# A change to a kernel

A Trainium2 kernel in raw Bass. Each change is traced through the code before it is run; then its result is given, and at the end why.

## The inputs

From the reference program:

~~~python
kernel_name = 'mk_gnn_preln_d4_gnn_r8_0593c1'
~~~

The reference program's inputs, by name, type and shape:

~~~text
x: float32 [6250, 128]
src: int32 [106250]
dst: int32 [106250]
edge_attr_128: float32 [106250, 128]
node_type_3: int32 [6250]
L0_gnn_global_context: float32 [64]
L0_gnn_Wk: float32 [3, 128, 128]
L0_gnn_Wq: float32 [3, 128, 128]
L0_gnn_Wv: float32 [3, 128, 128]
L0_gnn_rel_att: float32 [8, 16, 16]
L0_gnn_rel_msg: float32 [8, 16, 16]
L0_gnn_rel_pri: float32 [8]
L0_gnn_Wa: float32 [3, 128, 128]
L0_gnn_skip: float32 [3]
L0_gnn_ln_g: float32 [128]
L0_gnn_ln_b: float32 [128]
L0_gnn_film_w: float32 [64, 256]
L0_gnn_film_b: float32 [256]
L2_gnn_W_root: float32 [128, 128]
L2_gnn_b_root: float32 [128]
L2_gnn_W_msg: float32 [128, 128]
L2_gnn_W_src: float32 [128, 128]
L2_gnn_W_dst: float32 [128, 128]
L2_gnn_W_edge: float32 [128, 128]
L3_gnn_W_l: float32 [128, 128]
L3_gnn_b_l: float32 [128]
L3_gnn_W_r: float32 [128, 128]
L3_gnn_gamma: float32 [128]
L3_gnn_beta: float32 [128]
~~~

## The kernel

This version passes the check below. Parts that the changes do not touch are left out, as marked.

~~~python
import numpy as np
import concourse.bass as bass
from concourse import mybir
from contextlib import ExitStack
F32 = mybir.dt.float32
BF16 = mybir.dt.bfloat16
I32 = mybir.dt.int32
ALU = mybir.AluOpType
ACT = mybir.ActivationFunctionType
AX = mybir.AxisListType
P = 128
D = 128
HEADS = 8
# ... lines 14 to 18 left out
QUAD = 4
RING = 4
# ... lines 21 to 26 stand in the diff
NEG = -1e30
PAD_NODE = 1 << 20
SHARED_FROM = 14
SHARED_ADD = 2
def shared_due(i):
    return QUAD * (SHARED_FROM + SHARED_ADD + i)
# ... lines 33 to 55 left out
        self.whole_iters = -(-self.whole_live // UNROLL)
        ends = [max(self.blocks + -(-(whole - self.blocks) * (b + 1) // rest), shared_due(b)) for b in range(rest)] + [max(whole, shared_due(rest))]
        self.whole_turns = 1 + max(-(-e // GROUP) + rest - b for b, e in enumerate(ends))
def wait(eng, sem, value):
    if isinstance(value, int) and value <= 0:
        return
    eng.wait_ge(sem, value)
def build(nc, sz, a):
    NB, NS, T = sz.blocks, sz.slots, sz.tiles
    NQ, PARTS = sz.quads, sz.parts
    LIVE = sz.live
    ctx = ExitStack()
    with ctx:
# ... lines 69 to 85 left out
        H = sb("H", [P, NS, D])
# ... lines 87 to 89 left out
        ACCR = sb("ACCR", [P, max(NS * 2 * D, accw + 4 * sz.span + (PARTS + 4) * HEADS * (GROUP + 2) + 4)])
        FLG = sb("FLG", [P, max(PARTS * fw // 2, 2 * QUAD * 2 * D + T + 2 * P, 3 * T)])
        MV = sb("MV", [P, RING, QUAD, D])
        G = sb("G", [P, RING * QUAD * 2 * D])
        SCR = sb("SCR", [P, 3072])
        S = sb("S", [P, RING, QUAD, P])
        ST = sb("ST", [P, 2, QUAD, P])
# ... lines 97 to 114 left out
        acc0 = ACCR[:, 0:accw].rearrange("p (b d) -> p b d", d=D + HEADS + 1)
        acc2 = ACCR[:, 0:NS * 2 * D].rearrange("p (b d) -> p b d", d=2 * D)
        acc3 = acc2[:, :, 0:D]
# ... lines 118 to 134 left out
        WTURNS = FLG[0:1, home:home + P].bitcast(I32)
        SHARED = FLG[0:1, home + P:home + P + 3 * NB].bitcast(I32).rearrange("o (k b) -> o k b", k=3)
        FARTHER = FLG[:, home + P + 3 * NB:home + P + 4 * NB]
# ... lines 138 to 141 left out
        RELALL = MV[:, :, :, :].rearrange("p r j d -> p (r j d)")[:, T:2 * T]
        RHS = FLG[:, 0:2 * QUAD * 2 * D].rearrange("p (r j d) -> p r j d", r=2, j=QUAD)
        G2 = G[:, :].rearrange("p (r j d) -> p r j d", r=RING, j=QUAD)
# ... lines 145 to 151 stand in the diff
        CARRIES = PB[3][:, 3 * P:3 * P + 2]
        BREAKS = PSA[:, :, :, :].rearrange("p r j d -> p (r j d)")[0:1, 0:PARTS * P]
        IOTAP = PB[0][:, 0:P]
        dve_done = sem("dve_done")
        consts = sem("consts")
        def edge_sems(n):
            s = {"onehot_ready": sem(f"onehot_ready_{n}")} if n != "scores" else {}
            if n != "scores":
                s |= {k: sem(f"{k}_{n}") for k in ("agg_done", "rows_added")}
            if n != "messages":
                s["gathered"] = [sem(f"gathered{r}_{n}") for r in range(DEEP if n in ("degree", "mean") else RING)]
# ... lines 163 to 165 left out
        def at(i, u, d, ring=RING):
            v = u + d
            i = i + v // UNROLL if v // UNROLL else i
            v %= UNROLL
            return i * UNROLL + v, v % ring, i * (UNROLL // ring) + v // ring, v
# ... lines 171 to 182 left out
        def steps(eng, fn, trailing, iters=sz.iters):
            for i in range(iters):
                for u in range(UNROLL):
                    fn(i, u)
            for v in range(trailing):
                fn(iters + v // UNROLL, v % UNROLL)
        LAG = sz.part_iters + 1
# ... lines 190 to 195 left out
        def layer0_steps(eng, fn, hook=None):
            last = sz.iters + LAG
            at_edge = {0, 1, sz.iters, LAG - 1, LAG, last - 1, last} | set(hooks) | set(range(sz.iters - sz.part_iters, sz.iters))
            i = 0
            while i <= last:
                if i in hooks and hook:
                    hook(hooks.index(i))
                on = (i <= sz.iters, i >= LAG)
# ... lines 204 to 225 left out
        TURNS_ALL = sz.turns
        per_iter = UNROLL // QUAD
        WTURNS_ALL, WLIVE = sz.whole_turns, sz.whole_live
        def turn_at(i, u, d, turns=TURNS_ALL):
            v = u - d
            i = i + v // UNROLL if v // UNROLL else i
            v %= UNROLL
            if v % QUAD != 1:
                return None
            t, r = i * per_iter + v // QUAD, (v // QUAD) % 2
            return (t, r) if not isinstance(t, int) or 0 <= t < turns else None
# ... lines 237 to 243 stand in the diff
            return q - d - SHARED_FROM if 0 <= q - d - SHARED_FROM < NB else None
        def shared_added_by(q):
            return min(max(q - SHARED_FROM - SHARED_ADD + 1, 0), NB)
        def tiles_by(t, more):
            return min(t * GROUP + more, LIVE * QUAD) if isinstance(t, int) else t * GROUP + more
        def after(d):
            return QUAD * (TURNS_ALL - 1) + 2 + d - NQ
        HIST_STEPS = LIVE // 2
        OUT_KNOWN = HIST_STEPS + BEHIND
        FIRST = max(2 * TURNS_ALL, OUT_KNOWN + 1 + OUT_KNOWN % 2)
# ... lines 254 to 259 left out
        def early_steps(eng, fn, last):
            calm = HIST_STEPS // UNROLL
            first = FIRST // UNROLL + 3
# ... lines 263 to 291 left out
        def bc(ap, shape, dim):
            return ap.unsqueeze(dim).to_broadcast(shape)
# ... lines 294 to 332 left out
        table_out = sem("table_out")
# ... lines 334 to 338 left out
        NE = NB + 1
# ... lines 340 to 343 left out
        NC = sz.cols
# ... lines 345 to 367 left out
        ON_ACT = (NS, NS * 3 // 5, NS * 21 // 50)
# ... lines 369 to 400 left out
        order, step_b, when, due, seen = (cut(NE) for _ in range(5))
# ... lines 402 to 445 left out
        WHOLEP = PB[3][:, :]
        SHAREDP = [PB[2 + r][:, 0:P] for r in range(2)]
        SAGEP = [PB[1][:, P * (2 + r):P * (3 + r)] for r in range(2)]
        SHAREDH = ST[:, :, :, :].rearrange("p r j e -> p (r j) e").rearrange("p (r k) e -> p r k e", k=2)
        RANK_FROM, RANK_SPREAD, RANK_READ = 20, 11, 14
        LATE_FROM, WHOLE_KNOWN_AT, WHOLE_STORED_AT = 6 * UNROLL - RANK_READ, 32, 36
        CAST_AT, TURN_FROM, PUT_FROM = 20, 24, 27
        SOME = [(0, 0, 4), (0, 4, NC), (1, 0, 4), (1, 4, NC)]
        PRJ = G[:, 2048:4096]
        MB = PRJ[:, 0:2 * WK].rearrange("p (r t d) -> p r t d", r=2, t=3)
        HT = PRJ[:, 2 * WK:4 * WK].rearrange("p (r t d) -> p r t d", r=2, t=3)
# ... lines 457 to 464 left out
        TILE_ROWS = PSA[:, :, :, :].rearrange("p r j d -> p (r j d)").rearrange("p (k e) -> p k e", k=2)
# ... lines 466 to 472 left out
        def pe_proj(pe, n):
            s, (ni, w, cols) = proj[n], proj_w[n]
            pe.wait_ge(s["inputs"], 1)
            def step(b, r):
                if n == 0 and isinstance(b, int) and b == PLAN_TURNED:
                    pe.wait_ge(planned, TILES_KNOWN)
                    for c in range(NC):
                        for k, f in enumerate((RELF, SRCF)):
                            last = nc.tensor.transpose(TILE_ROWS[:, k, c * P:(c + 1) * P], f[:, c, :], ident[:, :])
# ... lines 482 to 489 left out
                if has_block(b):
                    pe.wait_ge(s["placed"], b + 1)
                    wait(pe, s["copied"], b - 1)
                    for t in range(ni):
                        last = nc.tensor.transpose(PB[r][:, t * P:(t + 1) * P], MB[:, r, t, :], ident[:, :])
                    last.then_inc(s["turned"], 1)
                m = b - 1
                if has_block(m):
                    pe.wait_ge(s["copied"], m + 1)
                    wait(pe, s["evacuated"], m - 1)
                    for t in range(ni):
                        last = nc.tensor.matmul(PB[2 + (1 - r)][:, 0:cols], HT[:, 1 - r, t, :], w(t),
# ... lines 502 to 504 left out
        def act_proj(act, n, ahead=None):
            s, (ni, w, cols) = proj[n], proj_w[n]
            def step(b, r):
# ... lines 508 to 519 left out
        def dve_proj(dve, n, plan=None):
# ... lines 521 to 524 left out
            def step(b, r):
# ... lines 526 to 548 left out
                if has_block(m):
                    dve.wait_ge(s["multiplied"], m + 1)
                    ps = PB[2 + rm]
# ... lines 552 to 562 left out
                    copy(STG[:, rm, :], ps[:, 0:2 * D]).then_inc(s["evacuated"], 1)
            pairs(dve, step, 2 if n == 0 else 4, PLAN_LEAD if n == 0 else 2)
            dve.wait_ge(s["evacuated"], NS)
        def sp_tiles(sp, k):
# ... lines 567 to 569 left out
            rows = slice(k * GROUP, (k + 1) * GROUP)
            sp.dma_start(flagd.rearrange("t (c k) e -> k t c e", k=ROWS_OF)[k], STARTS[rows, :, :]).then_inc(tiles_stored, 16)
            sp.dma_start(reld.rearrange("(c h t g) e -> h g t c e", h=PER_COL, t=GROUP, g=sz.chunk)[k // sz.chunk, k % sz.chunk],
                         RELB[rows, :, :]).then_inc(tiles_stored, 16)
        def sp_proj(sp, n):
            s = proj[n]
            def step(b, r):
# ... lines 577 to 588 left out
        ps = [edge_sems(n) for n in names]
        scored = {k: sem(k + "_scores") for k in ("far_known", "st_made", "q_spread", "multiplied", "reduced", "grp_turned", "grp_copied")}
        row_loaded = [sem(f"row_loaded{r}_scores") for r in range(RING)]
        mv_stored = [sem(f"mv_stored{r}") for r in range(RING)]
        mv_loaded = [sem(f"mv_loaded{r}") for r in range(RING)]
# ... lines 594 to 597 left out
        ea_loaded = [sem(f"ea_loaded{r}") for r in range(RING)]
# ... lines 599 to 607 left out
        SAGE_STEPS, SAGE_BIASED, SAGE_SPREAD, SAGE_FACTORS, SAGE_SCALED = 7, 1, 3, 5, 7
        rows_read = {0: scored["multiplied"], 2: ps[2]["agg_done"], 3: gated["multiplied"], 4: ps[4]["agg_done"]}
        PROD = SCR[:, 0:1024].rearrange("p (r j d) -> p r j d", r=2, j=QUAD)
        ABUF = SCR[:, 1024:1280].rearrange("p (r c) -> p r c", r=2)
        WMW = D + HEADS + 1
# ... lines 613 to 620 stand in the diff
        HC = LIVE * QUAD
        LO = FLG[:, 0:HC // 2].bitcast(BF16)
        HI = FLG[:, HC // 2:HC].bitcast(BF16)
        SRCPM = FLG[:, HC:2 * HC].bitcast(I32)
        SRCTMP = FLG[:, 2 * HC:3 * HC].bitcast(I32)
        RELROW = SCR[:, 0:512].bitcast(BF16).rearrange("p (r e) -> p r e", r=2)
        EA = SCR[:, 1024:3072].rearrange("p (r j e) -> p r j e", r=RING, j=QUAD)
        MEANS = SCR[:, 0:4 * D].rearrange("p (r k d) -> p r k d", r=2, k=2)
        TURNED = SCR[:, 4 * D:8 * D].rearrange("p (r k d) -> p r k d", r=2, k=2)
        YB = SCR[:, 8 * D:10 * D].rearrange("p (r d) -> p r d", r=2)
        eps_col, minus_p = small[:, 14:15], small[:, 15:16]
        TS = MASK[:, :, :].rearrange("p b t -> p (b t)")[:, 0:32].rearrange("p (r k) -> p r k", r=2)
# ... lines 633 to 638 stand in the diff
                skip_runtime_bounds_check_because=reg_note)
            return values
# ... lines 641 to 657 left out
        def whole_rows(q, j):
            k = q * QUAD + j
            return QT[:, k, :] if k < NB else G1[:, q % DEEP, j, :]
        def pool_gathers(pool, n, rows, table):
            s = ps[n]
            ring = len(s["gathered"])
            for q in range(NQ if n == 0 else LIVE):
                slot, turn = q % ring, q // ring
                if n == 0 and all(position(k) >= LIVE * QUAD for k in range(q * QUAD, q * QUAD + QUAD)):
                    continue
                if turn:
                    pool.wait_ge(rows_read[n], q - ring + 1)
                    if n == 0:
                        pool.wait_ge(mv_stored[slot], turn * 16)
# ... lines 672 to 680 left out
        def _(pool):
# ... lines 682 to 701 left out
            with nc.allow_non_contiguous_dma(reason="single flags"):
                for h in range(HEADS):
                    nc.gpsimd.dma_start(flags[h:P:HEADS, :, 0:sz.span], starts).then_inc(flags_in, 16)
                    nc.gpsimd.dma_start(flags[h:P - HEADS:HEADS, :, sz.span:sz.span + 1], starts[1:GROUP, :, 0:1]).then_inc(flags_in, 16)
# ... lines 706 to 712 left out
            pool.wait_ge(ps[1]["rows_added"], T)
            nc.gpsimd.tensor_copy(SCR[:, 0:T].rearrange("p (m t g) -> p m t g", m=PARTS, t=GROUP), ordered(REL[:, :])).then_inc(reordered, 1)
            pool.wait_ge(reordered, 1)
            nc.gpsimd.tensor_copy(REL[:, :], SCR[:, 0:T]).then_inc(reordered, 1)
# ... lines 717 to 722 left out
            pool.wait_ge(table_out, 48)
# ... lines 724 to 750 left out
        def sp_edge_rows(sp):
            def step(i, u):
                q, slot, turn, v = at(i, u, 0)
# ... lines 754 to 777 left out
        def sp_layer0(sp):
# ... lines 779 to 783 left out
            def step(i, u, scores, messages):
                q, slot, _, _ = at(i, u, EARLY)
                if scores and valid(q):
                    row(q, slot)
                q, slot, turn, _ = at(i - LAG, u, 0)
                if messages and valid(q):
                    if q >= NQ - 2 * RING:
                        sp.wait_ge(mv_stored[slot], (turn + 1) * 16)
                    wait(sp, weighted["weighted"], q - RING + 1)
                    sp.dma_start(MV[:, slot, :, :].rearrange("p j d -> p (j d)"),
                                 mvd[bass.ds(q, 1), :, :].rearrange("o p f -> (o p) f")).then_inc(mv_loaded[slot], 16)
                q, slot, turn, _ = at(i, u, 0)
                if scores and valid(q):
                    sp.wait_ge(s["gathered"][slot], gathered_by(q, slot, turn))
# ... lines 798 to 812 left out
        def _(sp):
# ... lines 814 to 836 left out
            sp.wait_ge(ps[1]["rows_added"], T)
            with nc.allow_non_contiguous_dma(reason="single words"):
                for m in range(PARTS):
                    run = slice(m * GROUP * sz.chunk, (m + 1) * GROUP * sz.chunk)
                    sp.dma_start(BROW[:, run].rearrange("o (t g) -> o t g", t=GROUP),
                                 metad[0:1, run].rearrange("o (g t) -> o t g", t=GROUP)).then_inc(rows_in, 16)
# ... lines 843 to 846 left out
            for some in (slice(0, half_act), slice(ON_ACT[2], NS), slice(half_act, ON_ACT[2])):
# ... lines 848 to 851 left out
                sp.dma_start(table[:, some, :], H[:, some, :]).then_inc(table_out, 16)
# ... lines 853 to 856 left out
            with nc.allow_non_contiguous_dma(reason="single words"):
                for m in range(PARTS):
                    run = slice(m * GROUP * sz.chunk, (m + 1) * GROUP * sz.chunk)
                    sp.dma_start(SROW[:, run].rearrange("o (t g) -> o t g", t=GROUP),
                                 metad[1:2, run].rearrange("o (g t) -> o t g", t=GROUP)).then_inc(srow_in, 16)
# ... lines 862 to 865 left out
            for k, name in enumerate(("w_l", "w_r")):
                sp.dma_start(W[:, k * D:(k + 1) * D], a[name]).then_inc(w_next, 16)
            for k, name in enumerate(("b_l", "gamma", "beta")):
# ... lines 869 to 871 left out
            sp_results(sp)
# ... lines 873 to 885 stand in the diff
                wait(pe, sage["sage_copied"], t)
                if t:
                    pe.wait_ge(sage["dve_step"], (t - 1) * SAGE_STEPS + SAGE_BIASED)
# ... lines 889 to 895 stand in the diff
                nc.tensor.matmul(SAGEP[r], TURNED[:, r, 0, :], W[:, 0:D], start=True, stop=False)
                nc.tensor.matmul(SAGEP[r], TURNED[:, r, 1, :], W[:, D:2 * D], start=False, stop=True
                                 ).then_inc(sage["sage_multiplied"], 1)
        def pe_mean(pe):
            def step(i, u):
                q, slot, turn, v = at(i, u, 0)
                pe_sage(pe, i, u)
                if q < WLIVE:
# ... lines 904 to 910 stand in the diff
                    head, tail = shared(pe, 1, n), shared(pe, 2, n)
                    pe.wait_ge(shared_ready, n + 1)
                    for k, where in enumerate((head, tail)):
# ... lines 914 to 920 stand in the diff
                q, slot, turn, v = at(i, u, 0)
                now = early_turn(i, u, 3, hist)
                if now:
# ... lines 924 to 926 left out
                    nc.tensor.transpose(PB[1][:, r * P:(r + 1) * P], HN[:, r, :], ident[:, :]).then_inc(t_["turned"], 1)
                now = early_turn(i, u, 4, hist)
                if now:
# ... lines 930 to 932 left out
                    own = PB[2 + r][:, 3 * D:4 * D]
                    nc.tensor.matmul(PB[2 + r][:, :], HNT[:, r, :], W[:, 0:4 * D], start=True, stop=False, skip_group_check=True)
# ... lines 935 to 939 left out
                if hist:
                    pe.wait_ge(hist_ready, q + 1)
                    for k in range(2):
# ... lines 943 to 949 stand in the diff
                    pe.wait_ge(planned, WINDOWS_CAST + len(SOME))
                some = (q - TURN_FROM) // QUAD
                if q == TURN_FROM + some * QUAD and 0 <= some < len(SOME):
                    pe.wait_ge(planned, WINDOWS_CAST)
                    pe.wait_ge(planned, WINDOWS_CAST + some)
                    k, first, end = SOME[some]
                    for c_ in range(first, end):
                        window = DSTM[:, c_, 1:P + 1] if k else SRCM[:, c_ * P:(c_ + 1) * P]
                        last = nc.tensor.transpose(WHOLEP[:, (c_ - first) * P:(c_ - first + 1) * P], window, ident[:, :])
                    last.then_inc(reckoned, 1)
                _, deep, round_, _ = at(i, u, 0, DEEP)
# ... lines 961 to 967 stand in the diff
            pe.wait_ge(firsts_put, 1)
            nc.tensor.matmul(FIRSTP, ones, FIRSTD, start=True, stop=True).then_inc(firsts_spread, 1)
            pe.wait_ge(counted, 1)
            nc.tensor.matmul(PB[0][:, 0:NE], ones, cnt, start=True, stop=True).then_inc(reckoned, 1)
            pe.wait_ge(planned, KEYS_KNOWN)
            nc.tensor.matmul(PB[3][:, 2 * D:2 * D + 3 * NB], ones[0:NB, :], PICK[0:NB, :, :].rearrange("p k b -> p (k b)"),
                             start=True, stop=True).then_inc(reckoned, 1)
            pe.wait_ge(w_loaded, 16 * 13)
            for t in range(TYPES):
                nc.tensor.matmul(PB[1][:, t * D:(t + 1) * D], WKT[:, t, :], ATTB, start=True, stop=True)
                nc.tensor.matmul(PB[2][:, t * D:(t + 1) * D], WVT[:, t, :], MSGB, start=True, stop=True)
            pe.wait_ge(planned, FILM_IN)
            nc.tensor.matmul(PB[3][:, 0:2 * D], CTXB, FILMW, start=True, stop=True).then_inc(reckoned, 1)
# ... lines 981 to 986 left out
            def hop(*products):
                hops[0] += 1
                pe.wait_ge(hop_in, hops[0])
                for lhs, rhs, dst in products:
                    last = nc.tensor.matmul(dst, lhs, rhs, start=True, stop=True)
                last.then_inc(hop_out, 1)
# ... lines 993 to 999 left out
            def step(i, u, scores, messages):
# ... lines 1001 to 1005 left out
                q, slot, turn, v = at(i, u, -1)
                if scores and valid(q):
# ... lines 1008 to 1010 left out
                    for j in range(QUAD):
                        if j == 1:
                            pe.wait_ge(ps[0]["gathered"][slot], gathered_by(q, slot, turn))
                        last = nc.tensor.matmul(QD[v % 2][:, j, :], ST[:, v % 2, j, :],
                                                QT[:, bass.ds(blocks[j], 1), :].rearrange("p o d -> p (o d)"), start=True, stop=True)
                    last.then_inc(s["q_spread"], 1)
                q, slot, turn, v = at(i, u, -3)
# ... lines 1018 to 1024 left out
                q, slot, turn, v = at(i - LAG, u, 0)
# ... lines 1026 to 1036 left out
                        pe.wait_ge(carries_read, hooks.index(i) + 1)
                    nc.tensor.transpose(AEP, ATS[:, (v // 4) % 2, :], ident[:, :]).then_inc(w["grp_turned"], 1)
# ... lines 1039 to 1045 stand in the diff
                    hop((CLINE(5), CLINE(4)[:, 24:24 + HEADS], HOP[:, 0:HEADS]))
                if isinstance(i, int) and i == LAG - 2 and u == UNROLL - 1:
                    for n in range(2):
                        hop(*((BRKC[:, n * PARTS + k:n * PARTS + k + 1], ident[:, :], BREAKS[:, k * P:(k + 1) * P]) for k in range(PARTS)))
            layer0_steps(pe, step)
# ... lines 1051 to 1055 left out
            def step(i, u):
                q, slot, turn, v = at(i, u, 0)
                if live(q):
                    blocks = registers(pe, BROW, q, NB)
                    pe.wait_ge(ea_loaded[slot], (turn + 1) * 64)
# ... lines 1061 to 1068 left out
                    pe.wait_ge(ps[3]["gathered"][slot], (turn + 1) * 64)
                    nc.tensor.matmul(QD[v % 2], ident[:, :], G2[:, slot, :, 0:D], start=False, stop=True,
                                     skip_group_check=True).then_inc(s["pre_done"], 1)
# ... lines 1072 to 1078 stand in the diff
            pe_mean(pe)
        @block.scalar
        def _(act):
# ... lines 1082 to 1094 left out
            def turn_root(s, i, u, d, every, nth, turns=TURNS_ALL):
                now = turn_at(i, u, d, turns)
                if now:
                    t, r = now
                    act.wait_ge(s["dve_step"], t * every + nth)
                    nc.scalar.activation(TS[:, r, 8:9], TS[:, r, 7:8], ACT.Sqrt, bias=eps_col).then_inc(s["spread_out"], 1)
            def act_degree(act):
                t_ = mixed
                def step(i, u, hist):
                    now = early_turn(i, u, 5, hist)
                    if now:
# ... lines 1106 to 1110 left out
                        nc.scalar.copy(MIXED[:, r, :], PB[2 + r][:, 0:2 * D]).then_inc(t_["staged"], 1)
                    now = early_turn(i, u, 3, hist)
                    if now:
# ... lines 1114 to 1116 left out
                        nc.scalar.copy(HNT[:, r, :], PB[1][:, r * P:(r + 1) * P]).then_inc(t_["copied"], 1)
# ... lines 1118 to 1136 left out
            for k in range(2):
                nc.scalar.copy(W3[:, :, k * D:(k + 1) * D], PB[1 + k][:, 0:3 * D].rearrange("p (t d) -> p t d", t=3)).then_inc(w_made, 1)
# ... lines 1139 to 1158 left out
            def step(i, u, scores, messages):
                q, slot, turn, v = at(i - LAG, u, -1)
# ... lines 1161 to 1164 left out
                q, slot, turn, v = at(i - LAG, u, -2)
                if messages and valid(q):
                    if v % 4 == 0:
                        act.wait_ge(w["grp_copied"], group_of(i - LAG, u, -2) + 1)
                    wait(act, ps[1]["agg_done"], q - 1)
# ... lines 1170 to 1172 left out
                q, slot, turn, v = at(i, u, 0)
                if scores and valid(q):
                    act.wait_ge(row_loaded[slot], (turn + 1) * 16)
                    far = RELROW0[:, slot, :]
                    nc.scalar.activation(far, far, ACT.Square, bias=minus_p).then_inc(s["far_known"], 1)
                    qm = (i - LAG) * UNROLL + u - 2
# ... lines 1179 to 1183 left out
                q, slot, turn, v = at(i, u, -3)
# ... lines 1185 to 1188 left out
                q, slot, turn, v = at(i - LAG, u, 0)
# ... lines 1190 to 1201 left out
            def spread_rows(q, turn, v):
                act.wait_ge(rel_loaded[v % 2], (turn + 1) * 16)
# ... lines 1204 to 1208 left out
            def step(i, u):
                q, slot, turn, v = at(i, u, -1)
                if live(q):
                    act.wait_ge(s["pre_done"], q + 1)
                    nc.scalar.activation(RHS[:, v % 2, :, D:2 * D], QD[v % 2], ACT.Sigmoid).then_inc(s["gate_done"], 1)
                q, slot, turn, v = at(i, u, 1)
# ... lines 1215 to 1218 left out
                if now:
# ... lines 1220 to 1223 left out
                    nc.scalar.activation(line_of(H, b), line_of(X, b), ACT.Relu, bias=TS[:, r, 9:10],
                                         scale=TS[:, r, 8:9]).then_inc(settled["rows_normed"], 1)
            spread_rows(0, 0, 0)
            steps(act, step, after(4))
            act.wait_ge(settled["rows_normed"], TURNS_ALL)
# ... lines 1229 to 1274 stand in the diff
                if n is not None:
                    wait(dve, shared_done, n - 3)
                    for k in range(2):
                        where = shared(dve, 1 + k, n)
                        last = nc.vector.tensor_scalar(SHAREDH[:, n % 4, k, :], IOTAP, RELALL[:, bass.ds(where, 1)], FARTHER[:, n:n + 1],
                                                       ALU.subtract, ALU.is_equal)
# ... lines 1281 to 1302 stand in the diff
                    c_(nc.vector.tensor_copy(SRCM, SRCALL))
                    windows = DSTM[:, :, 1:P + 1]
# ... lines 1305 to 1307 left out
                some = (q - PUT_FROM) // QUAD
                if q == PUT_FROM + some * QUAD and 0 <= some < len(SOME):
                    dve.wait_ge(reckoned, RANKS_SPREAD + some + 1)
                    k, first, end = SOME[some]
# ... lines 1312 to 1319 stand in the diff
                add(2)
# ... lines 1321 to 1324 left out
                if isinstance(i, int) and i * UNROLL + u == OUT_KNOWN:
                    out_known()
                now = early_turn(i, u, 6, hist)
                if now:
# ... lines 1329 to 1333 left out
                    nc.vector.tensor_tensor(row, row, PB[2 + r][:, 3 * D:4 * D], ALU.add).then_inc(t_["settled"], 1)
# ... lines 1335 to 1339 left out
                if now:
                    t, r = now
                    wait(dve, ps[2]["rows_added"], tiles_by(t, 0))
# ... lines 1343 to 1345 left out
            early_steps(dve, step, 6)
            dve.wait_ge(ps[2]["rows_added"], LIVE * QUAD)
        @block.vector
# ... lines 1349 to 1360 stand in the diff
                wait(dve, s["rows_added"], q * QUAD)
                blocks = registers(dve, BROWW if n == 4 else BROW, q, NB)
                def add(j):
                    rows = acc[:, bass.ds(blocks[j], 1), :].rearrange("p o d -> p (o d)")
                    if j == 0:
# ... lines 1366 to 1372 stand in the diff
                    v_.bn_stats(STATS[:, b, :], src[:, b, :]).then_inc(stats_taken, 1)
# ... lines 1374 to 1388 left out
            def normalise(src, dst, relu=True):
                first = ON_ACT[norms[0] - 1]
# ... lines 1391 to 1720 left out
            def whole_plan(k):
# ... lines 1722 to 1777 left out
                if k == WHOLE_KNOWN_AT:
# ... lines 1779 to 1782 left out
                    c(v_.scalar_tensor_tensor(turn_fw[:, 1:2], rankw, order_w[:, NB - 2:NB - 1], turn_fw[:, 1:2], ALU.mult, ALU.add))
                    c(v_.tensor_copy(turnIw, turn_fw))
# ... lines 1785 to 1797 stand in the diff
                if score:
# ... lines 1799 to 1809 left out
                if weigh:
                    dve.wait_ge(w["prob_put"], qm + 1)
# ... lines 1812 to 1817 left out
                if isinstance(i, int) and i in hooks[1:] and u == 3:
                    dve.wait_ge(ps[1]["rows_added"], hooks.index(i) * sz.chunk * GROUP)
# ... lines 1820 to 1832 left out
            dve.wait_ge(ps[1]["rows_added"], T)
# ... lines 1834 to 1876 left out
            def mix_stats(s, t, r):
                b = turn_block(dve, t)
                both, x_row = line_of(acc2, b), line_of(X, b)
# ... lines 1880 to 1883 left out
            degree(dve, c, onehot, row_adder, mix_stats, mix_factors, out_known)
            s, s_ = gated, settled
            def chain(t, done):
                return TurnChain(s_["dve_step"], t * GATE_STEPS + done)
# ... lines 1888 to 1900 stand in the diff
                if now:
# ... lines 1902 to 1904 left out
                if now:
                    t, r = now
                    both = line_of(acc2, turn_block(dve, t))
                    c_ = chain(t, 0)
                    wait(dve, ps[3]["rows_added"], tiles_by(t, 0))
# ... lines 1910 to 1912 left out
                if now:
# ... lines 1914 to 1918 left out
                    wait(dve, ps[3]["rows_added"], tiles_by(t, QUAD))
# ... lines 1920 to 1922 left out
                if now:
                    t, r = now
                    b = turn_block(dve, t)
                    used = line_of(acc3, b)
                    c_ = chain(t, GATE_USED)
                    wait(dve, ps[3]["rows_added"], tiles_by(t, 2 * QUAD))
                    c_(v_.tensor_scalar(used, used, 0.0, None, ALU.mult))
                    turn_stats(c_, s_, line_of(X, b), r)
            steps(dve, step, after(4))
# ... lines 1932 to 1957 stand in the diff
                    dve.wait_ge(s_["sage_multiplied"], t + 1)
# ... lines 1959 to 1965 stand in the diff
                    wait(dve, ps[4]["rows_added"], whole_by(t))
                    wait(dve, shared_added, shared_added_by(i * UNROLL + u))
                    b = whole_block(dve, t)
                    v_.tensor_scalar(MEANS[:, r, 0, :], line_of(acc3, b), st1[:, bass.ds(b, 1)], None, ALU.mult
                                     ).then_inc(s_["mean_put"], 1)
            dve.wait_ge(turns_in, 32)
            dve.wait_ge(rows_in, 16 * (2 + PARTS))
            dve.wait_ge(planned, WINDOWS_CAST + len(SOME))
            mean(dve, onehot, row_adder, sage_rows)
def kernel(x, src, dst, edge_attr_128, node_type_3, **w):
# ... lines 1976 to 1979 left out
    sz = Sizes(x.shape[0], src.shape[0])
    rows = sz.slots * P
# ... lines 1982 to 1986 left out
    def windows(v, value, before=0):
# ... lines 1988 to 2019 left out
~~~

## The check

Each version is built for the chip and then run in the instruction-level simulator with its race detector on. The run must end, and the outputs must be finite and agree with the reference within bounds. A version can fail by a data race, a semaphore race, a deadlock, NaN or inf, wrong values, a read of memory that it has not written, or a refusal by the build. The simulator fills memory that was never written with NaN and refuses most reads of bytes that still belong to an earlier tile. The race detector takes semaphore waits and drains, with what follows from them, as order. Queue order serves between TensorE's matmuls and transposes, except in the row-tile case below; on another engine it does not order a compute instruction's write after an earlier compute instruction's read, whatever the distance. It also counts as data races, when nothing orders them, two engines on one PSUM bank and 32-partition quadrant, reads included; two matmuls from different row tiles of one tiling mode into one bank and quadrant; and two Pool instructions in which different Q7 cores both read or both write the same 16 partitions, the cores being counted from each operand's start partition. A wait on an engine's compute instruction covers its earlier compute instructions. Most reads of SBUF or PSUM bytes last written under another tensor's name are refused, padding included.

## Change 1, to the kernel above

~~~diff
--- before.py
+++ after.py
@@ -21,6 +21,8 @@
 DEEP = 8
 UNROLL = 8
 BEHIND = 3
+FAR = 5
+HOTS = 5
 PIECE = 7
 EARLY = 2
 GROUP = 16
@@ -145,7 +147,7 @@
         G1 = G[:, :].rearrange("p (r j d) -> p r j d", r=DEEP, j=QUAD)
         PSA = ctx.enter_context(nc.psum_tensor("PSA", [P, 2, QUAD, 2 * D], F32))
         PB = [ctx.enter_context(nc.psum_tensor(f"PB{i}", [P, 512], F32)) for i in range(4)]
-        PSQ = PSA[:, :, :, :].rearrange("p r j d -> p (r j d)").rearrange("p (r j d) -> p r j d", r=BEHIND + 1, j=QUAD)
+        PSQ = PSA[:, :, :, :].rearrange("p r j d -> p (r j d)").rearrange("p (r j d) -> p r j d", r=RING, j=QUAD)
         QD = [PB[1 + r][:, :].rearrange("p (j d) -> p j d", j=QUAD) for r in range(2)]
         HOP = PB[3][:, 3 * P:4 * P]
         ENDS = PB[3][0:1, 2 * P:4 * P]
@@ -237,7 +239,7 @@
         def whole_turn(i, u, d):
             return turn_at(i, u, d, WTURNS_ALL)
         def whole_after(d):
-            return max(QUAD * (WTURNS_ALL - 1) + 2 + d, WLIVE + BEHIND) - sz.whole_iters * UNROLL
+            return max(QUAD * (WTURNS_ALL - 1) + 2 + d, WLIVE + FAR) - sz.whole_iters * UNROLL
         def whole_by(t):
             return min(t * GROUP, WLIVE * QUAD)
         def shared_at(q, d):
@@ -613,8 +615,9 @@
         WM = SCR[:, 1280:1280 + 2 * QUAD * WMW].rearrange("p (r j d) -> p r j d", r=2, j=QUAD)
         AE = SCR[:, 2400:2656].rearrange("p (r c) -> p r c", r=2)
         ATS = SCR[:, 2656:2912].rearrange("p (r e) -> p r e", r=2)
-        LOH = SCR[:, 0:2048].bitcast(BF16).rearrange("p (r j c) -> p r j c", r=2 * RING, j=QUAD)
-        HIH = SCR[:, 2048:2048 + RING * QUAD * NS].bitcast(BF16).rearrange("p (r j c) -> p r j c", r=2 * RING, j=QUAD)
+        LOH = SCR[:, 0:HOTS * QUAD * P].bitcast(BF16).rearrange("p (r j c) -> p r j c", r=2 * HOTS, j=QUAD)
+        HIH = H[:, QUAD:QUAD + 8, :].rearrange("p b d -> p (b d)")[:, 0:HOTS * QUAD * NS].bitcast(BF16).rearrange(
+            "p (r j c) -> p r j c", r=2 * HOTS, j=QUAD)
         HN = SCR[:, 0:2 * D].rearrange("p (r d) -> p r d", r=2)
         HNT = SCR[:, 2 * D:4 * D].rearrange("p (r d) -> p r d", r=2)
         MIXED = SCR[:, 4 * D:8 * D].rearrange("p (r d) -> p r d", r=2)
@@ -633,6 +636,31 @@
         ATP = PB[3][:, 0:P]
         AEP = PB[3][:, P:2 * P]
         HISTP = PB[2][:, 0:NS]
+        four = [PSQ[:, r, :, :] for r in range(RING)]
+        more = [PB[r][:, :].rearrange("p (j d) -> p j d", j=QUAD) for r in range(4)]
+        WHOLES_READ, SHARED_READ = PUT_FROM + QUAD * (len(SOME) - 1) + 1, SHARED_FROM + SHARED_ADD + NB
+        degree_phases = [(0, four + [more[1]]), (WHOLES_READ, four + [more[1], more[3]]), (HIST_STEPS, four)]
+        mean_phases = [(0, four), (SHARED_READ, four + [more[2], more[3]])]
+        def phase_of(phases, q):
+            return max((first, k) for k, (first, _) in enumerate(phases) if first <= max(q, 0))[1]
+        def bank_of(phases, q):
+            first, banks = phases[phase_of(phases, q)]
+            return banks[(q - first) % len(banks)]
+        def bank_freed(phases, q):
+            earlier = [g for g in range(max(q - 12, 0), q) if bank_of(phases, g) is bank_of(phases, q)]
+            return earlier[-1] if earlier else -1
+        def added_by(phases, v):
+            done = -1
+            for step in range(v + 1):
+                done = max(done, min(step - len(phases[phase_of(phases, step)][1]) + 1, done + 2))
+            return done
+        def degree_hot(q):
+            return S[:, q % HOTS, :, :] if q % HOTS < RING else H[:, 0:QUAD, :]
+        def mean_hot(q):
+            return S[:, q % HOTS, :, :] if q % HOTS < RING else FLG[:, 0:QUAD * P].rearrange("p (j e) -> p j e", j=QUAD)
+        def bank_free(pe, s, phases, q):
+            if bank_freed(phases, q) >= added_by(phases, q):
+                pe.wait_ge(s["rows_added"], (bank_freed(phases, q) + 1) * QUAD)
         def registers(eng, row, q, most):
             _, values = nc.values_load_multi_w_load_instructions(
                 row[0:1, bass.ds(q * QUAD, QUAD)], engines=[eng.engine], min_val=0, max_val=most,
@@ -873,13 +901,13 @@
             last = NB - 1
             sp.dma_start(a["out"][last * P:sz.nodes, :], X[0:sz.nodes - last * P, last, :]).then_inc(out_stored, 16)
             sp.wait_ge(out_stored, 16 * (WTURNS_ALL + 1))
-        def pe_agg(pe, n, q, slot, par, rhs, width, banks=None):
+        def pe_agg(pe, n, hot, bank, rhs, width):
             s = ps[n]
             for j in range(QUAD):
-                last = nc.tensor.matmul((PSA if banks is None else banks)[:, par, j, 0:width], S[:, slot, j, :], rhs(j), start=True, stop=True)
+                last = nc.tensor.matmul(bank[:, j, 0:width], hot[:, j, :], rhs(j), start=True, stop=True)
             last.then_inc(s["agg_done"], 1)
         def pe_sage(pe, i, u):
-            now = whole_turn(i, u, 2)
+            now = whole_turn(i, u, 4)
             if now:
                 t, r = now
                 pe.wait_ge(sage["mean_put"], t + 1)
@@ -889,7 +917,7 @@
                 pe.wait_ge(sage["own_put"], t + 1)
                 nc.tensor.transpose(PB[1][:, 0:P], MEANS[:, r, 0, :], ident[:, :])
                 nc.tensor.transpose(PB[1][:, P:2 * P], MEANS[:, r, 1, :], ident[:, :]).then_inc(sage["sage_turned"], 1)
-            now = whole_turn(i, u, 3)
+            now = whole_turn(i, u, 5)
             if now:
                 t, r = now
                 pe.wait_ge(sage["sage_copied"], t + 1)
@@ -904,7 +932,8 @@
                     _, deep, round_, _ = at(i, u, 0, DEEP)
                     pe.wait_ge(ps[4]["gathered"][deep], (round_ + 1) * 64)
                     pe.wait_ge(ps[4]["onehot_ready"], q + 1)
-                    pe_agg(pe, 4, q, slot, slot, lambda j: whole_rows(q, j), D, PSQ)
+                    bank_free(pe, ps[4], mean_phases, q)
+                    pe_agg(pe, 4, mean_hot(q), bank_of(mean_phases, q), lambda j: whole_rows(q, j), D)
                 n = shared_at(q, 0)
                 if n is not None:
                     wait(pe, shared_added, n - 1)
@@ -914,7 +943,7 @@
                         last = nc.tensor.matmul(SHAREDP[n % 2], SHAREDH[:, n % 4, k, :],
                                                 QT[:, bass.ds(where, 1), :].rearrange("p o d -> p (o d)"), start=k == 0, stop=k == 1)
                     last.then_inc(shared_done, 1)
-            steps(pe, step, whole_after(3), sz.whole_iters)
+            steps(pe, step, whole_after(5), sz.whole_iters)
         def pe_degree(pe):
             s, t_ = ps[2], mixed
             def step(i, u, hist):
@@ -943,7 +972,7 @@
                         for j in range(QUAD):
                             first = isinstance(q, int) and q == 0 and j + k == 0
                             final = isinstance(q, int) and q == HIST_STEPS - 1 and j == QUAD - 1 and k == 1
-                            nc.tensor.matmul(HISTP, LOH[:, (2 * v + k) % (2 * RING), j, :], HIH[:, (2 * v + k) % (2 * RING), j, :],
+                            nc.tensor.matmul(HISTP, LOH[:, (2 * q + k) % (2 * HOTS), j, :], HIH[:, (2 * q + k) % (2 * HOTS), j, :],
                                              start=first, stop=final, skip_group_check=True)
                 elif isinstance(q, int) and q == HIST_STEPS:
                     pe.wait_ge(w_next, 16 * 7)
@@ -961,7 +990,8 @@
                 pe.wait_ge(s["gathered"][deep], (round_ + 1) * 64)
                 if not hist:
                     pe.wait_ge(s["onehot_ready"], q + 1)
-                pe_agg(pe, 2, q, slot, slot, lambda j: G1[:, deep, j, :], D, PSQ)
+                bank_free(pe, s, degree_phases, q)
+                pe_agg(pe, 2, degree_hot(q), bank_of(degree_phases, q), lambda j: G1[:, deep, j, :], D)
             early_steps(pe, step, 4)
         @block.tensor
         def _(pe):
@@ -1039,7 +1069,7 @@
                 q, slot, turn, v = at(i - LAG, u, -3)
                 if messages and valid(q):
                     pe.wait_ge(w["weighted"], q + 1)
-                    pe_agg(pe, 1, q, 2 + v % 2, v % 2, lambda j: WM[:, v % 2, j, :], WMW)
+                    pe_agg(pe, 1, S[:, 2 + v % 2, :, :], PSA[:, v % 2, :, :], lambda j: WM[:, v % 2, j, :], WMW)
                 if isinstance(i, int) and i in hooks[1:] and u == 3:
                     pe.wait_ge(w["grp_copied"], hooks.index(i) * sz.chunk + 1)
                     pe.wait_ge(s["grp_copied"], min(i * 2, sz.groups))
@@ -1072,7 +1102,7 @@
                 q, slot, turn, v = at(i, u, -1)
                 if live(q):
                     pe.wait_ge(s["multiplied"], q + 1)
-                    pe_agg(pe, 3, q, slot, v % 2, lambda j: RHS[:, v % 2, j, :], 2 * D)
+                    pe_agg(pe, 3, S[:, slot, :, :], PSA[:, v % 2, :, :], lambda j: RHS[:, v % 2, j, :], 2 * D)
             steps(pe, step, 1)
             pe.wait_ge(w_next, 16 * 12)
             pe.wait_ge(turns_in, 32)
@@ -1229,46 +1259,46 @@
             s = sage
             act.wait_ge(turns_in, 32)
             def step(i, u):
-                now = whole_turn(i, u, 2)
+                now = whole_turn(i, u, 4)
                 if now:
                     t, r = now
                     act.wait_ge(s["sage_turned"], t + 1)
                     wait(act, s["sage_multiplied"], t - 1)
                     nc.scalar.copy(TURNED[:, r, :, :].rearrange("p k d -> p (k d)"), PB[1][:, 0:2 * P]).then_inc(s["sage_copied"], 1)
-                turn_root(s, i, u, 4, SAGE_STEPS, SAGE_SPREAD, WTURNS_ALL)
-                now = whole_turn(i, u, 5)
+                turn_root(s, i, u, 6, SAGE_STEPS, SAGE_SPREAD, WTURNS_ALL)
+                now = whole_turn(i, u, 7)
                 if now:
                     t, r = now
                     act.wait_ge(s["dve_step"], t * SAGE_STEPS + SAGE_FACTORS)
                     nc.scalar.activation(YB[:, r, :], YB[:, r, :], ACT.Identity, bias=TS[:, r, 9:10],
                                          scale=TS[:, r, 8:9]).then_inc(s["rows_normed"], 1)
-                now = whole_turn(i, u, 6)
+                now = whole_turn(i, u, 8)
                 if now:
                     t, r = now
                     act.wait_ge(s["dve_step"], t * SAGE_STEPS + SAGE_SCALED)
                     nc.scalar.activation(YB[:, r, :], YB[:, r, :], ACT.Gelu).then_inc(s["gelu_out"], 1)
-                now = whole_turn(i, u, 1)
+                now = whole_turn(i, u, 3)
                 if now:
                     t, r = now
                     wait(act, s["sage_turned"], t - 1)
                     nc.scalar.copy(MEANS[:, r, 1, :], line_of(H, whole_block(act, t))).then_inc(s["own_put"], 1)
-            steps(act, step, whole_after(6), sz.whole_iters)
+            steps(act, step, whole_after(8), sz.whole_iters)
         def mean(dve, onehot, row_adder, more):
             def step(i, u):
-                q, slot, turn, v = at(i, u, 0)
+                q = i * UNROLL + u
+                due = range(added_by(mean_phases, q - 1) + 1, added_by(mean_phases, q) + 1)
                 n = shared_at(q, SHARED_ADD)
                 if n is not None:
-                    dve.wait_ge(ps[4]["rows_added"], (q - BEHIND) * QUAD)
+                    dve.wait_ge(ps[4]["rows_added"], added_by(mean_phases, q) * QUAD)
                     row = line_of(acc3, shared(dve, 0, n))
                     dve.wait_ge(shared_done, n + 1)
                     nc.vector.tensor_tensor(row, row, SHAREDP[n % 2], ALU.add).then_inc(shared_added, 1)
-                qa, aslot, _, _ = at(i, u, -BEHIND)
-                add = row_adder(4, acc3, D, qa, aslot, banks=PSQ)
+                add = row_adder(4, acc3, D, due[-1], bank_of(mean_phases, due[-1])) if due else lambda j: None
                 if n is not None:
                     dve.wait_ge(shared_added, n + 1)
                 add(0)
                 if q < WLIVE:
-                    onehot(4, q, slot)
+                    onehot(4, q, mean_hot(q))
                 add(1)
                 add(2)
                 n = shared_at(q, 0)
@@ -1281,22 +1311,26 @@
                     last.then_inc(shared_ready, 1)
                 add(3)
                 more(i, u)
-            steps(dve, step, whole_after(7), sz.whole_iters)
+            steps(dve, step, whole_after(9), sz.whole_iters)
             dve.wait_ge(ps[4]["rows_added"], WLIVE * QUAD)
         def degree(dve, c_, onehot, row_adder, stats, factors, out_known):
             t_ = mixed
             def step(i, u, hist):
-                q, slot, turn, v = at(i, u, -BEHIND)
-                add = row_adder(2, acc3, D, q, slot, banks=PSQ)
                 q, slot, turn, v = at(i, u, 0)
                 hist = hist and live(q)
+                due = range(added_by(degree_phases, q - 1) + 1, added_by(degree_phases, q) + 1)
+                for k in due[:-1]:
+                    add = row_adder(2, acc3, D, k, bank_of(degree_phases, k))
+                    for j in range(QUAD):
+                        add(j)
+                add = row_adder(2, acc3, D, due[-1], bank_of(degree_phases, due[-1])) if due else lambda j: None
                 def low(k):
                     cols = bass.ds(q * (2 * QUAD) + k * QUAD, QUAD)
-                    return nc.vector.tensor_tensor(LOH[:, (2 * v + k) % (2 * RING), :, :], bc(IOTAP, [P, QUAD, P], 1),
+                    return nc.vector.tensor_tensor(LOH[:, (2 * q + k) % (2 * HOTS), :, :], bc(IOTAP, [P, QUAD, P], 1),
                                                    LO[:, cols].unsqueeze(2).to_broadcast([P, QUAD, P]), ALU.is_equal)
                 def high(k):
                     cols = bass.ds(q * (2 * QUAD) + k * QUAD, QUAD)
-                    return nc.vector.tensor_tensor(HIH[:, (2 * v + k) % (2 * RING), :, :], bc(IOTAP[:, 0:NS], [P, QUAD, NS], 1),
+                    return nc.vector.tensor_tensor(HIH[:, (2 * q + k) % (2 * HOTS), :, :], bc(IOTAP[:, 0:NS], [P, QUAD, NS], 1),
                                                    HI[:, cols].unsqueeze(2).to_broadcast([P, QUAD, NS]), ALU.is_equal)
                 if q == CAST_AT:
                     dve.wait_ge(windows_in, 64 * NC)
@@ -1312,8 +1346,10 @@
                     nc.vector.tensor_copy((RELALL if k else SRCALL)[:, first * P:end * P], WHOLEP[:, 0:(end - first) * P]).then_inc(planned, 1)
                 add(0)
                 if live(q):
-                    onehot(2, q, slot)
+                    onehot(2, q, degree_hot(q))
                 add(1)
+                if q == 0:
+                    dve.wait_ge(table_out, 48)
                 if hist:
                     low(0)
                     high(0)
@@ -1349,12 +1385,12 @@
         def _(dve):
             c = Chain(dve, dve_done)
             v_ = nc.vector
-            def onehot(n, q, slot):
+            def onehot(n, q, hot):
                 rel = RELALL if n == 4 else REL
-                return v_.tensor_tensor(S[:, slot, :, :], bc(IOTAP, [P, QUAD, P], 1),
+                return v_.tensor_tensor(hot, bc(IOTAP, [P, QUAD, P], 1),
                                         rel[:, bass.ds(q * QUAD, QUAD)].unsqueeze(2).to_broadcast([P, QUAD, P]),
                                         ALU.is_equal).then_inc(ps[n]["onehot_ready"], 1)
-            def row_adder(n, acc, width, q, par, on=True, banks=PSA):
+            def row_adder(n, acc, width, q, bank, on=True):
                 s = ps[n]
                 if not (on and (0 <= q < WLIVE if n == 4 else (valid if n == 1 else live)(q))):
                     return lambda j: None
@@ -1366,7 +1402,7 @@
                         dve.wait_ge(s["agg_done"], q + 1)
                     else:
                         dve.wait_ge(s["rows_added"], q * QUAD + j)
-                    v_.tensor_tensor(rows, rows, banks[:, par, j, 0:width], ALU.add).then_inc(s["rows_added"], 1)
+                    v_.tensor_tensor(rows, rows, bank[:, j, 0:width], ALU.add).then_inc(s["rows_added"], 1)
                 return add
             def moments(src, blocks):
                 for b in blocks:
@@ -1785,13 +1821,13 @@
                     dve.sem_inc(planned, 1)
             def step(i, u, scores, messages):
                 q, slot, turn, v = at(i - LAG, u, -4)
-                add = row_adder(1, acc0, WMW, q, v % 2, messages)
+                add = row_adder(1, acc0, WMW, q, PSA[:, v % 2, :, :], messages)
                 add(0)
                 qm, mslot, mturn, mv = at(i - LAG, u, -2)
                 weigh = messages and valid(qm)
                 if weigh:
                     dve.wait_ge(mv_loaded[mslot], (mturn + 1) * 16)
-                    onehot(1, qm, 2 + mv % 2)
+                    onehot(1, qm, S[:, 2 + mv % 2, :, :])
                 add(1)
                 q, slot, turn, v = at(i, u, -2)
                 score = scores and valid(q)
@@ -1888,13 +1924,13 @@
             def step(i, u):
                 q, slot, turn, v = at(i, u, 0)
                 if live(q):
-                    onehot(3, q, slot)
+                    onehot(3, q, S[:, slot, :, :])
                 q, slot, turn, v = at(i, u, -1)
                 if live(q):
                     dve.wait_ge(s["gate_done"], q + 1)
                     v_.tensor_tensor(RHS[:, v % 2, :, 0:D], G2[:, slot, :, D:2 * D], RHS[:, v % 2, :, D:2 * D], ALU.mult).then_inc(s["multiplied"], 1)
                 q, slot, turn, v = at(i, u, -2)
-                add = row_adder(3, acc2, 2 * D, q, v % 2)
+                add = row_adder(3, acc2, 2 * D, q, PSA[:, v % 2, :, :])
                 for j in range(QUAD):
                     add(j)
                 now = turn_at(i, u, 4)
@@ -1932,26 +1968,26 @@
             dve.wait_ge(ps[3]["rows_added"], LIVE * QUAD)
             s_ = sage
             def sage_rows(i, u):
-                now = whole_turn(i, u, 7)
+                now = whole_turn(i, u, 9)
                 if now:
                     t, r = now
                     b = whole_block(dve, t)
                     dve.wait_ge(s_["gelu_out"], t + 1)
                     wait(dve, out_stored, (t - 2) * 16)
                     v_.tensor_tensor(line_of(X, b), line_of(X, b), YB[:, r, :], ALU.add).then_inc(s_["rows_final"], 1)
-                now = whole_turn(i, u, 6)
+                now = whole_turn(i, u, 8)
                 if now:
                     t, r = now
                     c_ = TurnChain(s_["dve_step"], t * SAGE_STEPS + SAGE_FACTORS)
                     dve.wait_ge(s_["rows_normed"], t + 1)
                     c_(v_.tensor_tensor(YB[:, r, :], YB[:, r, :], ROWS[:, 1, :], ALU.mult))
                     c_(v_.tensor_tensor(YB[:, r, :], YB[:, r, :], ROWS[:, 2, :], ALU.add))
-                now = whole_turn(i, u, 5)
+                now = whole_turn(i, u, 7)
                 if now:
                     t, r = now
                     c_ = TurnChain(s_["dve_step"], t * SAGE_STEPS + SAGE_SPREAD)
                     turn_factors(c_, s_, t, r)
-                now = whole_turn(i, u, 4)
+                now = whole_turn(i, u, 6)
                 if now:
                     t, r = now
                     c_ = TurnChain(s_["dve_step"], t * SAGE_STEPS)
@@ -1959,7 +1995,7 @@
                     wait(dve, s_["rows_final"], t - 1)
                     c_(v_.tensor_tensor(YB[:, r, :], SAGEP[r], ROWS[:, 0, :], ALU.add))
                     turn_stats(c_, s_, YB[:, r, :], r)
-                now = whole_turn(i, u, 1)
+                now = whole_turn(i, u, 3)
                 if now:
                     t, r = now
                     wait(dve, s_["sage_turned"], t - 1)
~~~

### Trace

1. Hunks in order.
- Constants `FAR = 5`, `HOTS = 5`; `PSQ` is cut by `r=RING` (4, same as `BEHIND + 1`).
- `whole_after` uses `WLIVE + FAR`.
- `LOH` becomes ten slots in `SCR[:, 0:2560]`; `HIH` moves to `H` blocks 4 to 11.
- New phase tables and helpers, `degree_hot` with `H[:, 0:QUAD, :]`, `mean_hot` with `FLG[:, 0:512]`, and `bank_free`.
- `pe_agg` takes a hot buffer and a bank. Sage turns move two steps later on PE, ACT and DVE.
- `mean` and `degree` add rows by `due`; a `table_out` wait appears at `q == 0`.
- `onehot` and `row_adder` signatures change; the calls with `n` 1 and 3 keep the same buffers as before.

2. Shapes. `LOH`: 5*4*128 = 2560 words, 5120 bf16 = 10*4*128, inside `SCR` (3072). `HIH`: 20*NS words bitcast to 10*4*NS, taken from 1024 words, so NS must be at most 51 and H needs 12 blocks. The value of NS is not printed; the old layout only required 16*NS to fit in 1024. This stays an unclosed condition, not evidence of failure. No tensor grows.

3. Banks. `PSA` has 2048 words per partition, four 2 KiB banks; each `four[r]` is one bank and each `more[r]` is one bank. `WHOLES_READ` = 27 + 12 + 1 = 40. The degree phases use 5 banks (with PB1), then 6 from step 40 (with PB3), then 4 from `HIST_STEPS`. IOTAP stays in PB0 and HISTP in PB2, neither of which is in the degree list.

4. `added_by` by hand in degree: step 4 gives 0, step 39 gives 35, step 40 gives max(35, 35) = 35, so `due` is empty there. Step 41 gives 36. Let h = HIST_STEPS, with h beyond the second phase's start. Then h-1 gives h-6, h gives min(h-3, h-4) = h-4, h+1 gives h-2, and h+2 gives h-1. Two tiles can be due; the loop over `due[:-1]` emits all four additions of the first. Every tile is added once, in order, and `rows_added` still counts by q*4+j.

5. Does PE overwrite a bank before its addition is read? With five banks at step q, the freed tile is q-5 and `added_by(q)` = q-4, so no explicit wait is emitted. The DVE additions of q-5 precede the one-hot of q, and PE waits for `onehot_ready`, or for the `hist_ready` of that step. The wait covers the earlier DVE instructions. With six banks, freed q-6 is below q-5, the same argument. At q = 40, `four[0]` was last used by 35, which is not below 35, so PE waits for `rows_added` 144, provided by DVE at step 39. At q = 41, tile 36 is awaited. DVE adds it in step 41 after `agg_done` 37, which PE has already given.

6. Can the phase change at h deadlock? In the worst case `four[0]` was used by h-1, and PE at h waits for rows of h-1. DVE adds them in step h+2. Its additions in steps h to h+2 need only `agg_done` up to h, which tiles up to h-1 provide. The one-hots in those steps do not need aggregation h: slot reuse reaches only h-3. There is no cycle. Tiles h-1 in PB1 or PB3 are added by h+2, and `OUT_KNOWN` is h+3 with `FIRST` later. The turns that transpose into PB1 or multiply into PB2/PB3 come afterwards and consume DVE data.

7. Hot slots. `onehot(q)` overwrites slot q%5, last read by aggregation q-5. In the six-bank phase, `add(0)` of q-5 waits for `agg_done` at least q-4, meaning exactly tile q-5 is done, and stands before the one-hot. At the empty step 40, tile 35 was already awaited at 39. Five hot slots are just enough. `LOH` and `HIH` use the same q%5; the histogram matmuls stand before the same step's `pe_agg` on PE, so `agg_done` covers their reads. The indices (2q+k)%10 agree between PE and DVE.

8. New use of H. `sp.dma_start(table[:, some, :], H[:, some, :])` runs three times, each with 16 on `table_out`. DVE waits for 48 before the first `high(0)`, and the hot buffer in H is first written at q = 4. The read-before-overwrite is ordered, and the full count means that the data has landed, as the Trainium skill states in its DMA page. Does a mixed-layer turn read H itself? `mix_stats` names `acc2` and `X`; the lines that form HN are left out. The printed gated step writes `line_of(H, b)` from X for every turn before `mean` reads it. No printed degree line reads old H.

9. PB3 in degree: the DVE copies of `WHOLEP` are at 27, 31, 35, 39. The first aggregation into PB3 is at 45 (index 5), and PE has waited for a DVE signal later than step 39. PB1 is first used at q = 4, after layer 0's reads. No PE transpose into PB1 occurs before the turns. All aggregation groups in these banks use `start=True, stop=True`, disjoint in time from other groups.

10. Mean. `SHARED_READ` = 16 + NB. The last shared addition is in step 15 + NB, and PB2 is first aggregated into at SHARED_READ + 4, after a one-hot that follows that addition. `bank_freed` returns -1, but `onehot_ready` gives the order. `SAGEP` and the sage transposes stay in PB1, which the mean list does not contain. The shared wait `added_by(q) * QUAD` equals (q-3)*4 in all of phase 0, the old number. At the change two `due` ranges are empty and no tile is lost.

11. `mean_hot` in `FLG[:, 0:512]`: these words held RHS in the gated layer. Its PE reads are covered by the wait on `ps[3]["rows_added"]` for all tiles. `home`, the start of WTURNS, SHARED and FARTHER, is set in left-out lines; the size term 2048 + T + 2P fits it lying behind RHS. RHS already overwrites words 0 to 2047 before the mean.

12. Sage delay. Turn t at delay 3 runs at q = 4t+4. With six banks `added_by` is 4t-1, exactly the 16t rows that `whole_by(t)` asks, and `more` follows `add(3)`. At delay 1 it would have stalled on its own queue; the move to 3 closes this. All other delays move by the same two steps (PE 4, 5; ACT 3, 4, 6, 7, 8; DVE 3, 6, 7, 8, 9), so rings of two keep their distances. The last addition, tile WLIVE-1, comes at step WLIVE+4 and `WLIVE + FAR` steps include it; the last turn at delay 9 needs 4(W-1)+11 steps, also included.

13. `early_steps` and its iteration are left out; the helpers need integer q. Nothing printed passes a register there: the `q == CAST_AT` test is plain, and `steps` uses `range`. The calls with `n` 1 and 3 get the same slots as before: `S[:, 2 + v % 2]` with `PSA[:, v % 2]`, and `S[:, slot]` with `PSA[:, v % 2]`.

14. Weighing. No printed access lacks an order and no wait closes a cycle. The riskiest new access is the one-hot and histogram data in H; `dve.wait_ge(table_out, 48)` and the `agg_done` waits close it. The remaining doubt is NS above 51 and an unseen reader of H. The forecast is a pass.

Verdict before the run: it passes the check (chance of passing: 76 in 100).

### Result

The version failed with a data race.

~~~text
RaceCondition: Single-core race (core 0)
READ(ACCR) without proper synchronization with prior op WRITE(ACCR) which is DVE instruction #6682, but this READ is only synchronized with DVE instructions through #6681.
Prior Instruction I-96707 : DVE TensorTensor out=[dt.float32@ACCR_set:R[DVE_tmp_96712][[12800, 128], [1, 128]]] in=[dt.float32@ACCR_set:R[DVE_tmp_96712][[12800, 128], [1, 128]], dt.float32@PSA_set+896:[[2048, 128], [1, 128]]] op=AluOpType.add  update:S[rows_added_mean]++1
Current Instruction I-96717 : DVE TensorScalarPtr out=[dt.float32@SCR_set:[[3072, 128], [1, 128]]] in=[dt.float32@ACCR_set:R[DVE_tmp_96722][[12800, 128], [1, 128]], dt.float32@st1_set:R[DVE_tmp_96726][[50, 128], [1, 1]]] op0=AluOpType.mult reverse0=False op1=AluOpType.bypass reverse1=False apply_transpose=False is_tensor_scalar_addr=False is_scalar_tensor_tensor=False is_tensor_tensor_scan=False negate_second_output=False  update:S[mean_put_sage]++1
~~~

## Trying a fix

DVE's `tensor_scalar` into `MEANS` reads `ACCR` while the addition just before it, #6682, is unawaited. `PSA_set+896` is bank 1, `j == 3`. Turn t, moved to delay 3, reads at step 4t+4; with four banks, `added_by` is 4t+1, so 16t+8 rows were added, but `whole_by(t)` awaits 16t. Step 12 checked six banks only. The wait must count this step's additions, capped at `WLIVE`. The two register-held rows likely overlap here.

`mean_phases` hides a second fault: if `SHARED_READ` is 1 modulo 4, PE at that step awaits the preceding tile, which DVE adds four steps later, while DVE's delay-6 turn between awaits PE's next step. Starting the phase on a multiple of `RING` removes it.

~~~diff
--- before.py
+++ after.py
@@ -641,5 +641,5 @@
         WHOLES_READ, SHARED_READ = PUT_FROM + QUAD * (len(SOME) - 1) + 1, SHARED_FROM + SHARED_ADD + NB
         degree_phases = [(0, four + [more[1]]), (WHOLES_READ, four + [more[1], more[3]]), (HIST_STEPS, four)]
-        mean_phases = [(0, four), (SHARED_READ, four + [more[2], more[3]])]
+        mean_phases = [(0, four), (-(-SHARED_READ // RING) * RING, four + [more[2], more[3]])]
         def phase_of(phases, q):
             return max((first, k) for k, (first, _) in enumerate(phases) if first <= max(q, 0))[1]
@@ -2000,5 +2000,5 @@
                     t, r = now
                     wait(dve, s_["sage_turned"], t - 1)
-                    wait(dve, ps[4]["rows_added"], whole_by(t))
+                    wait(dve, ps[4]["rows_added"], min(added_by(mean_phases, i * UNROLL + u) + 1, WLIVE) * QUAD)
                     wait(dve, shared_added, shared_added_by(i * UNROLL + u))
                     b = whole_block(dve, t)
~~~

`more` follows `add(3)`, so the new wait counts only additions already issued and cannot block DVE on itself; it never falls below 16t before the cap. The rounded phase start still lies after the last shared addition, and PE's bank waits there need only DVE work that does not depend on a later PE step. What remains is a later write to `ACCR` after the read, and faults in six-bank steps that the stopped run may not have reached. Chance of passing: 80 in 100.

The patched version passed the check.

The run confirms that the read is now ordered after the newest addition; the patched version was not run on a chip. The patch cures the reported race and gives up up to three steps of the six-bank phase. The rounded start was not run alone. The cycle it excludes needs `SHARED_READ` at 1 modulo 4, and `NB` is not printed. That the two register-held rows overlap stays a guess.

## Why change 1 failed

The deciding rule is the check's: on DVE, queue order does not stand in for a semaphore wait, so a read of bytes that the addition just before it may have written needs a wait that counts that addition. The Trainium skill's VectorE page also reports stale same-engine reads on trn2. Before the change, turn t ran at q = 4t+2, where the newest tile was q-3 = 4t-1: exactly the 16t rows awaited. Chip harm is unclear: `ends` suggests that a turn's block is finished by 16t tiles. The lines that assign blocks to turns are left out.

The trace in hindsight. Step 12 went wrong: "With six banks `added_by` is 4t-1, exactly the 16t rows that `whole_by(t)` asks". It checked only the phase from `SHARED_READ` on, although step 10 gives q-3 for the newest tile of phase 0. The first turn shows the gap: at q = 4, tile 1 is added, then `more(i, u)` runs turn 0 with `wait(dve, ps[4]["rows_added"], 0)`, which is no wait at all.

The step noted that "`more` follows `add(3)`" without treating that adjacency as a hazard. The claim in step 14, "No printed access lacks an order", is therefore false. The recounts of the `due` ranges in steps 4 and 10 hold, and so do the waits at q = 40 and 41 in step 5.

The "no wait closes a cycle" of step 14 was not established either, because the bank change in mean was never checked against the sage waits. Whether the cycle named with the fix applied is open; the rounded start in the patched version excludes it.

To carry over. When a change moves a consumer later in a software pipeline while its semaphore count is a separate formula, compare that count with the newest same-engine write issued before the read that may touch the bytes read, in every phase and at turn 0. On VectorE a wait that is merely satisfiable may leave the adjacent write uncovered.
